# A change to a kernel

A Trainium2 kernel in raw Bass. Each change is traced through the code before it is run; then its result is given, and at the end why.

## The inputs

From the reference program:

~~~python
kernel_name = 'mk_conv_preact_d4_conv_nhwc256_r4_b1da8f'
~~~

The reference program's inputs, by name, type and shape:

~~~text
x: float32 [2, 64, 64, 64]
L0_conv_gcn_weight: float32 [256, 256]
L0_conv_gcn_bias: float32 [256]
L0_conv_gcn_qw: float32 [64, 256]
L0_conv_gcn_qb: float32 [64]
L0_conv_gcn_kw: float32 [64, 256]
L0_conv_gcn_kb: float32 [64]
L0_conv_gcn_vw: float32 [256, 256]
L0_conv_gcn_vb: float32 [256]
L0_conv_qw: float32 [64, 256]
L0_conv_qb: float32 [64]
L0_conv_kw: float32 [64, 256]
L0_conv_kb: float32 [64]
L0_conv_vw: float32 [256, 256]
L0_conv_vb: float32 [256]
L1_conv_W_in: float32 [256, 64]
L1_conv_W_conv: float32 [128, 1, 4]
L1_conv_b_conv: float32 [128]
L1_conv_W_xproj: float32 [36, 128]
L1_conv_W_dt: float32 [128, 4]
L1_conv_b_dt: float32 [128]
L1_conv_A_log: float32 [128, 16]
L1_conv_D_param: float32 [128]
L1_conv_W_out: float32 [64, 128]
L1_conv_gamma: float32 [64]
L1_conv_beta: float32 [64]
L2_conv_t_norm_w: float32 [2, 64]
L2_conv_t_Win: float32 [2, 64, 296]
L2_conv_t_Wconv: float32 [2, 160, 4]
L2_conv_t_bconv: float32 [2, 160]
L2_conv_t_dt_bias: float32 [2, 8]
L2_conv_t_A_log: float32 [2, 8]
L2_conv_t_D: float32 [2, 8]
L2_conv_t_gn_w: float32 [2, 128]
L2_conv_t_Wout: float32 [2, 128, 64]
L2_conv_b_norm_w: float32 [2, 64]
L2_conv_b_Win: float32 [2, 64, 296]
L2_conv_b_Wconv: float32 [2, 160, 4]
L2_conv_b_bconv: float32 [2, 160]
L2_conv_b_dt_bias: float32 [2, 8]
L2_conv_b_A_log: float32 [2, 8]
L2_conv_b_D: float32 [2, 8]
L2_conv_b_gn_w: float32 [2, 128]
L2_conv_b_Wout: float32 [2, 128, 64]
L3_conv_t_norm_w: float32 [2, 64]
L3_conv_t_Win: float32 [2, 64, 296]
L3_conv_t_Wconv: float32 [2, 160, 4]
L3_conv_t_bconv: float32 [2, 160]
L3_conv_t_dt_bias: float32 [2, 8]
L3_conv_t_A_log: float32 [2, 8]
L3_conv_t_D: float32 [2, 8]
L3_conv_t_gn_w: float32 [2, 128]
L3_conv_t_Wout: float32 [2, 128, 64]
L3_conv_b_norm_w: float32 [2, 64]
L3_conv_b_Win: float32 [2, 64, 296]
L3_conv_b_Wconv: float32 [2, 160, 4]
L3_conv_b_bconv: float32 [2, 160]
L3_conv_b_dt_bias: float32 [2, 8]
L3_conv_b_A_log: float32 [2, 8]
L3_conv_b_D: float32 [2, 8]
L3_conv_b_gn_w: float32 [2, 128]
L3_conv_b_Wout: float32 [2, 128, 64]
~~~

## The kernel

This version passes the check below. Parts that the changes do not touch are left out, as marked.

~~~python
from contextlib import ExitStack
import concourse.bass as bass
from concourse import mybir
F32 = mybir.dt.float32
BF16 = mybir.dt.bfloat16
ALU = mybir.AluOpType
ACT = mybir.ActivationFunctionType
AX = mybir.AxisListType
NB, L, CH = 2, 64, 64
P = NB * CH
TOK = L * L
BANK = 512
NCHUNK = TOK // BANK
NGROUP = L // 8
NH, HP, NS = 8, 16, 16
PADL = L + 3
S1 = 16
J1 = 4
NK1 = L // J1
SEQ1 = NB * J1
WORK = 6400
LAST1 = S1 + 2
LN_EXP = "natural_log_exp_and_others"
TANH_EXP = "exp_and_others"
LOG1P = (2.00000000788, 0.666663159351, 0.400248537234, 0.279614188352, 0.281746572615)
CONST_COLS = [("ident", 128), ("mean64", 128), ("pair", 128), ("ssum", 128), ("diag2", 64), ("toward", 64), ("stack", 64),
              ("restart", 512), ("dec_rhs", 512), ("dec_lhs", 128), ("thirds", 3), ("means", 48), ("pick0", 128), ("pick1", 128), ("two", 1), ("mask16", 16), ("maskbc", 16), ("ones", 128), ("eps6", 1), ("eps6x4", 1), ("eps5", 1),
              ("interp", 512), ("wy", 64)]
CALL_COLS = [("wx", 128), ("cxa", 128), ("cxb", 128), ("wbc", 128), ("cbca", 128), ("cbcb", 128),
# ... lines 30 to 35 left out
def width(cols):
    return sum(n for _, n in cols)
def spans(cols):
    at, out = 0, {}
    for name, n in cols:
        out[name] = (at, at + n)
        at += n
    return out
def program(nc, x, consts, pool_sel, state_sel, l0w, l1w, callw, out):
    ctx = ExitStack()
    with ctx:
        sems = {}
        def sb(name, cols):
            return ctx.enter_context(nc.sbuf_tensor(name, [128, cols], F32))[:, :]
        def sg(name):
            if name not in sems:
                sems[name] = ctx.enter_context(nc.semaphore(name))
            return sems[name]
        class Order:
            def __init__(self, eng, name, base=0):
                self.eng, self.name, self.base, self.n = eng, name, base, 0
            def __call__(self, ins):
                self.n += 1
                ins.then_inc(sg(self.name), 1)
                self.eng.wait_ge(sg(self.name), self.base + self.n)
        bank = [ctx.enter_context(nc.psum_tensor(f"bank{i}", [128, BANK], F32))[:, :] for i in range(8)]
        X = sb("X", TOK)
        Y = sb("Y", TOK)
        XP = sb("XP", 1 + L * PADL + 7)
        XN = XP[:, 0:TOK]
        Z2 = sb("Z2", 2 * TOK)
        O = sb("O", TOK)
        SS = sb("SS", TOK)
        SQ = sb("SQ", TOK)
# ... lines 70 to 76 left out
        def C(name, parts=128):
            a, b = Cs[name]
            return cst[0:parts, a:b]
# ... lines 80 to 83 left out
        def group_of(t3, direction, g):
            if direction == 0:
                return t3[:, :, 8 * g:8 * g + 8].rearrange("p i j -> p j i")
            return t3[:, 8 * g:8 * g + 8, :]
        def grid(t):
            return t.rearrange("p (q l) -> p q l", l=L)
        def xn_group(g):
            return XP3[:, 8 * g:8 * g + 8, 3:3 + L]
        NAMES = "MGC"
        kept = nc.dram_tensor("decays_kept", (3, 384, 512), BF16, kind="Internal").ap()
        squares = [O[:, BANK * h:BANK * h + BANK] for h in range(2)]
        gate, grown = O[:, 1024:1536], O[:, 1536:2048]
        SEQS = 8 * PADL
        X2 = [work[:, 1024 * i:1024 * i + 1024] for i in range(2)]
        XS = [[work[:, 2048 + SEQS * (2 * i + b):2048 + SEQS * (2 * i + b + 1)] for b in range(2)] for i in range(2)]
        BB = work[:, 4192:4704]
        LHS = [work[:, 5216 + 512 * i:5728 + 512 * i].bitcast(BF16) for i in range(2)]
        RHS = [SS[:, 2048 * i:2048 * i + 2048].bitcast(BF16) for i in range(2)]
        SPLITS = {name: extra[:, 768 * i:768 * i + 768].bitcast(BF16) for i, name in enumerate(NAMES)}
        SPLIT = {name: [extra[:, 256 * (3 * i + j):256 * (3 * i + j) + 256].bitcast(BF16) for j in range(3)]
                 for i, name in enumerate(NAMES)}
        C2 = extra[:, 2304:2816]
        TX, TBC = SQ[:, 0:512], SQ[:, 512:1024]
        GM = [SQ[:, 1024 + 512 * i:1536 + 512 * i] for i in range(2)]
        MM = [SQ[:, 2048 + 512 * i:2560 + 512 * i] for i in range(3)]
        DK = [SQ[:, 3584:4096], O[:, 2048:2560], O[:, 2560:3072]]
        wide = [4, 5, 7, 0, 1, 6, 3, 2]
        DT, dte, dtr, dty = (O[:, 512 * i:512 * i + 512] for i in range(4))
        dG, dH, dL, dC = (O[:, 2048 + 512 * i:2560 + 512 * i] for i in range(4))
        dM, rest_M, rest_G, rest_C = (SQ[:, 2048 + 512 * i:2560 + 512 * i] for i in range(4))
        token_scale, biased = dC, dL
        source, left_over = {"M": dM, "G": dG, "C": dC}, {"M": rest_M, "G": rest_G, "C": rest_C}
        z_banks = [4, 5, 7, 0, 4, 5, 7, 0, 4, 5, 7, 4, 5, 7, 4, 5]
        def folded(c):
            FW = FW2[c % 2]
            wx = [FW[:, 128 * t:128 * t + 128] for t in range(2)]
            wbc = [FW[:, 256 + 128 * t:384 + 128 * t] for t in range(2)]
            wog = [FW[:, 512 + 128 * h:640 + 128 * h] for h in range(2)]
            bias = [FW[:, 1600 + 64 * i:1664 + 64 * i].bitcast(BF16) for i in range(2)]
            return (wx, wbc, wog, FW[:, 768:1280], FW[:, 1280:1536].bitcast(BF16), bias, FW[:, 1728:1856],
                    small[:, 56 + c % 2:57 + c % 2])
        def weights_dt(c):
            return FW2[c % 2][:, 1856:1904]
        ones_b = FW2[0][:, 1536:1600].bitcast(BF16)
        expA = small[:, 16:17]
        w0, w1 = Y[:, 0:width(L0_COLS)], Y[:, 2320:2320 + width(L1_COLS)]
        assert width(L0_COLS) <= 2320 and 2320 + width(L1_COLS) <= TOK
        poolS, stateS = Z2[:, 0:2048], Z2[:, 2048:2048 + 4096]
        selBC = Z2[:, 6144:8192].bitcast(BF16)
        parts = [work[:, a:a + 256].bitcast(BF16) for a in (2560, 5632)]
        dt1, u1, z1 = ([SQ[:, a:a + 512], work[:, b:b + 512]] for a, b in ((3584, 3584), (2048, 4096), (2560, 4608)))
        rest = work[:, 3072:3584]
        hs = [Z2[:, 512 * i:512 * i + 512] for i in range(4)]
        c_copy = [Z2[:, 2048 + 512 * i:2560 + 512 * i] for i in range(4)]
        hc = [Y[:, 512 * i:512 * i + 512] for i in range(4)]
        st = SQ[:, 0:SEQ1 * PADL].rearrange("p (s l) -> p s l", l=PADL)
        def W0(name, parts=128):
            a, b = W0s[name]
            return w0[0:parts, a:b]
        def W1(name, parts=128):
            a, b = W1s[name]
            return w1[0:parts, a:b]
        x_tok = x.rearrange("b i j c -> b (i j) c")
        out_tok = out.rearrange("b i j c -> b (i j) c")
        Otok = O.rearrange("p (t b c) -> p t b c", b=2, c=64)
        ctx.enter_context(nc.allow_non_contiguous_dma("token-major rows of 64 channels"))
        block = ctx.enter_context(nc.Block())
        def rounds(eng, mod_pre, call, mod_post):
            for m in range(2):
                mod_pre(m)
                for n in range(2):
                    for d in range(2):
                        call(m, n, d, m * 4 + n * 2 + d)
                mod_post(m)
        def every(tau, period, offset, count, last=None):
            if last is not None and tau == last:
                return count - 1
            i, r = divmod(tau - offset, period)
            return i if r == 0 and 0 <= i < count - (last is not None) else None
        LAST, FIRST = L + 6, -9
        def kept_rows(name, g, b):
            return kept[NAMES.index(name), 48 * g + 24 * b:48 * g + 24 * b + 24, :]
        def decay_rows(eng, g, k, name):
            for b in range(NB):
                eng.dma_start(LHS[g % 2][32 * k + 6:32 * k + 30, :].rearrange("p (u b l) -> p u b l", b=2, l=L)[
                    :, :, b, :], kept_rows(name, g, b).rearrange("p (u l) -> p u l", l=L)).then_inc(
                        sg(f"decay_rows{g % 2}"), 16)
        def decay_cols(eng, g, k, name):
            for b in range(NB):
                at = 32 * k + 3 * b
                eng.dma_start(RHS[g % 2][at:at + 3, :].rearrange("j (h n) -> j h n", h=8),
                              kept_rows(name, g, b).rearrange("(h j) n -> j h n", j=3)).then_inc(
                    sg(f"decay_cols{g % 2}"), 16)
        def out_bank(g):
            return 7 if g < NGROUP - 1 else 6
        def z_at(i):
            return slice(TOK * (i % 2) + BANK * (i // 2), TOK * (i % 2) + BANK * (i // 2) + BANK)
        def z_due(tau):
            m, r = divmod(tau, 8)
            return 2 * m + (r == 4) if r in (2, 4) and 0 <= m < 8 else None
        def multiplied_by_dve(u):
            return (u - 1) % 8 in (7, 0, 4)
        def multiplied_until(u):
            return len([w for w in range(u + 1) if multiplied_by_dve(w)])
        def exponents_until(u):
            return u + 1 - multiplied_until(u)
        ABS_DVE = 24
        def taken_by_dve(u):
            return (u - 3) % 8 in (7, 0, 3)
        RH, RC = 4, 4
        def slots_of_states(slot, front):
            for s in range(S1):
                front(s, 0)
            for t in range(-2, NK1 * S1 + 5):
                slot(t)
        def next_front(t):
            return t // S1 + 1 if 0 <= t and t // S1 + 1 < NK1 else None
        def y_value(m, n, d):
            return m * 5 + n * 2 + d + 1
        @block.sync
        def _(sp):
            sp.dma_start(cst, consts).then_inc(sg("constants_loaded"), 16)
            for b in range(NB):
                sp.dma_start(Otok[:, :, b, :], x_tok[b].rearrange("(t p) c -> p t c", p=128)).then_inc(
                    sg("x_loaded"), 16)
            sp.dma_start(w0, l0w).then_inc(sg("stage0_weights_loaded"), 16)
            sp.dma_start(poolS, pool_sel).then_inc(sg("stage0_weights_loaded"), 16)
            sp.dma_start(w1, l1w).then_inc(sg("stage1_weights_loaded"), 16)
            sp.dma_start(stateS, state_sel).then_inc(sg("stage1_weights_loaded"), 16)
            for d in range(2):
                sp.dma_start(raws[d], callw[d]).then_inc(sg(f"block_weights_loaded{d}"), 16)
            def call(m, n, d, c):
                def rows_of_x(g):
                    sp.wait_ge(sg("normed"), c * 8 + g + 1)
                    if g >= 2:
                        sp.wait_ge(sg("x_projected"), c * 16 + 2 * (g - 1))
                        sp.wait_ge(sg("bc_projected"), c * 8 + g - 1)
                    a = SEQS * g
                    for b in range(NB):
                        own, dst = XP[64 * b:64 * b + 64, :], XS[g % 2][b]
                        sp.dma_start(dst[0:64, :], own[:, a + 1:a + 1 + SEQS]).then_inc(sg(f"x_rows{g % 2}"), 16)
                        sp.dma_start(dst[64:128, :], own[:, a:a + SEQS]).then_inc(sg(f"x_rows{g % 2}"), 16)
                def keep(name):
                    sp.wait_ge(sg(f"split_{name}"), c + 1)
                    sp.dma_start(kept[NAMES.index(name)].rearrange("(p j) n -> p (j n)", j=3), SPLITS[name]).then_inc(
                        sg(f"stored_{name}"), 16)
                def rows_of_decay(g):
                    if g >= 2:
                        sp.wait_ge(sg("decay_logs"), c * L + 8 * (g - 1))
                    decay_rows(sp, g, 0, "M")
                    decay_cols(sp, g, 0, "M")
                    decay_cols(sp, g, 1, "G")
                    decay_rows(sp, g, 1, "C")
                rows_of_x(0)
                rows_of_x(1)
                sp.wait_ge(sg("zeroed"), 1)
                keep("M")
# ... lines 241 to 266 left out
        def _(pe):
            mm, tr = nc.tensor.matmul, nc.tensor.transpose
            def groupnorm(g):
                pe.wait_ge(sg("gn_sum"), g + 1)
                mm(bank[7][:, 0:1], C("pair"), small[:, 0:1], start=True, stop=True).then_inc(sg("gn_mean"), 1)
                pe.wait_ge(sg("gn_square"), g + 1)
                mm(bank[7][:, 8:9], C("pair"), small[:, 2:3], start=True, stop=True).then_inc(sg("gn_var"), 1)
            def turn_in():
                pe.wait_ge(sg("constants_loaded"), 16)
                pe.wait_ge(sg("x_loaded"), 32)
                for k in range(8):
                    for t in range(4):
                        a = BANK * k + 128 * t
                        last = tr(bank[k][:, 128 * t:128 * t + 128], O[:, a:a + 128], ident)
                    last.then_inc(sg("in_turned"), 1)
            def turn_out():
                pe.wait_ge(sg("x_final"), 1)
                for k in range(8):
                    for t in range(4):
                        a = BANK * k + 128 * t
                        last = tr(bank[k][:, 128 * t:128 * t + 128], X[:, a:a + 128], ident)
                    last.then_inc(sg("out_in_psum"), 1)
            def stage0():
                def need(name):
                    pe.wait_ge(sg("stage0_dve"), DVE0.index(name) + 1)
                def done(ins):
                    ins.then_inc(sg("stage0_pe"), 1)
# ... lines 294 to 341 left out
                              xpT[:, 128 * hf:128 * hf + 128], start=(hf == 0), stop=(hf == 1))
                done(last)
                need("key")
                done(mm(bank[3][:, 0:16], SQ[0:64, 1728:1856], SQ[0:64, 1712:1728], start=True, stop=True))
                need("e2")
                done(tr(bank[4][0:16, 0:128], SQ[:, 1856:1872], ident))
                for hf in range(2):
                    mm(bank[5][0:16, 0:256], xpos[:, 16 * hf:16 * hf + 16], W0("v")[:, 256 * hf:256 * hf + 256],
                       start=(hf == 0), stop=False)
                done(mm(bank[5][0:16, 0:256], C("ones", 1)[:, 0:16], W0("vb", 1), start=False, stop=True))
                need("val")
                done(mm(bank[6][:, 0:256], SQ[0:16, 1888:2016], SQ[0:16, 2016:2272], start=True, stop=True))
                need("y")
                for hlo in range(4):
                    last = mm(bank[hlo // 2][:, 256 * (hlo % 2):256 * (hlo % 2) + 256],
                              C("interp")[:, 128 * hlo:128 * hlo + 128], SQ[:, 2272:2528], start=True, stop=True)
                done(last)
            def stage1():
                pe.wait_ge(sg("stage1_weights_loaded"), 32)
                xd, yz = SQ[:, 3072:3584], work[:, 1024:1536]
                pe.wait_ge(sg("s1_selectors"), 1)
                def front(s, f):
                    par = f % 2
                    if s == 0:
                        pe.wait_ge(sg("s1_staged"), 4 * f + 4)
                        mm(bank[0], W1("winx_a"), st[:, :, 3:3 + L], start=True, stop=False)
                        mm(bank[0], W1("winx_b"), st[:, :, 1:1 + L], start=False, stop=True).then_inc(
                            sg("s1_front_x"), 1)
                    if s == 4:
                        pe.wait_ge(sg("s1_u"), f + 1)
                        mm(bank[0], W1("wxp"), u1[par], start=True, stop=True).then_inc(sg("s1_dbl"), 1)
                    if s == 5:
                        if f >= 2:
                            pe.wait_ge(sg("s1_stored"), f - 1)
                        mm(bank[1], W1("wz"), st[:, :, 3:3 + L], start=True, stop=True).then_inc(
                            sg("s1_front_z"), 1)
                    if s == 8:
                        pe.wait_ge(sg("s1_xd"), f + 1)
                        pe.wait_ge(sg("s1_z"), f + 1)
                        mm(bank[1], W1("wdt")[96:128, :], xd[96:128, :], start=True, stop=True,
                           tile_position=(96, 0)).then_inc(sg("s1_dtp"), 1)
                def slot(t):
                    k, s = t // S1, t % S1
                    tb, ta = t + 2, t - 3
                    if tb < NK1 * S1:
                        part = parts[(tb // S1) % 2][0:96, :]
                        if tb % S1 == 0:
                            pe.wait_ge(sg("s1_split"), tb // S1 + 1)
                            pe.wait_ge(sg("s1_split_mid"), tb // S1 + 1)
                        if tb >= 2:
                            pe.wait_ge(sg("s1_dbu"), tb - 1)
                        one = 128 * (tb % S1)
                        mm(bank[4 + tb % 2], selBC[0:96, one:one + 128], part, start=True, stop=True).then_inc(
                            sg("s1_B"), 1)
                        if tb >= 1:
                            pe.wait_ge(sg("s1_c_copied"), tb)
                        mm(bank[6], selBC[0:96, 2048 + one:2176 + one], part, start=True, stop=True).then_inc(
                            sg("s1_C"), 1)
                    if next_front(t) is not None:
                        front(s, next_front(t))
                    if 0 <= ta < NK1 * S1:
                        pe.wait_ge(sg("s1_hc"), ta + 1)
                        if ta % S1 == 0 and ta >= S1:
                            pe.wait_ge(sg("s1_total"), ta // S1)
                        mm(bank[7], ident, hc[ta % 4], start=(ta % S1 == 0), stop=(ta % S1 == S1 - 1),
                           skip_group_check=True).then_inc(sg("s1_acc"), 1)
                    if k >= 1 and s == 4:
                        pe.wait_ge(sg("s1_gated"), k)
                        for b in range(NB):
                            last = mm(bank[1][64 * b:64 * b + 64, 0:256], W1("wout"), yz[:, 256 * b:256 * b + 256],
                                      start=True, stop=True)
                        last.then_inc(sg("s1_out"), 1)
                slots_of_states(slot, front)
                pe.wait_ge(sg("s1_stored"), NK1)
                for ch in range(NCHUNK):
                    mm(bank[ch], C("mean64"), O[:, BANK * ch:BANK * ch + BANK], start=True,
                       stop=True).then_inc(sg("ln_mean"), 1)
                for ch in range(NCHUNK):
                    pe.wait_ge(sg("ln_square"), ch + 1)
                    mm(bank[ch], C("mean64"), SQ[:, BANK * ch:BANK * ch + BANK], start=True,
                       stop=True).then_inc(sg("ln_var"), 1)
            def call(m, n, d, c):
                raw = raws[d]
                def W(name):
                    a, b = Ws[name]
                    return raw[:, a:b]
                (wxa, wxb), wbc, wog, Dhalf, bias_x, _, _, _ = folded(c)
                pe.wait_ge(sg("folded"), c + 1)
                pe.wait_ge(sg("y_ready"), y_value(m, n, d))
                order8 = (0, 2, 4, 6, 1, 3, 5, 7)
                for g in order8:
                    j, x_ = 32 * (g // 2), g % 2
                    mm(bank[2][j:j + 32, :], weights_dt(c)[:, 16 - 16 * x_:48 - 16 * x_], group_of(Y3, d, g),
                       start=(x_ == 0), stop=(x_ == 1), tile_position=(0, j), skip_group_check=True)
                for g in order8:
                    j, x_ = 32 * (g // 2), g % 2
                    pe.wait_ge(sg(f"squared{x_}"), c * 4 + g // 2 + 1)
                    last = mm(bank[3][j:j + 32, :], C("means")[:, 16 - 16 * x_:48 - 16 * x_],
                              SQ[:, BANK * g:BANK * g + BANK], start=(x_ == 0), stop=(x_ == 1),
                              tile_position=(0, j), skip_group_check=True)
# ... lines 442 to 450 left out
                def z(i):
                    pe.wait_ge(sg("normed"), c * NCHUNK + max(i // 2 + 1, min(i + 1, 4)))
                    earlier = [w for w in range(i) if z_banks[w] == z_banks[i]]
                    if earlier:
                        pe.wait_ge(sg("z_copied"), c * 16 + earlier[-1] + 1)
                    mm(bank[z_banks[i]], W(f"wz{i % 2}"), xn_group(i // 2), start=True, stop=True).then_inc(
                        sg("z_psum"), 1)
# ... lines 458 to 485 left out
                def scores(g):
                    pe.wait_ge(sg("bc_ready"), c * 8 + g + 1)
                    for u in range(8):
                        for b in range(NB):
                            h, a = slice(32 * b, 32 * b + 32), slice(64 * u, 64 * u + 64)
                            last = mm(bank[6][64 * b:64 * b + 64, a], BB[h, a], C2[h, a], start=True, stop=True,
                                      tile_position=(32 * b, 64 * b), skip_group_check=True)
                    last.then_inc(sg("scored"), 1)
                def decay_matmul(u, k):
                    r = (u // 8) % 2
                    a = L * (u % 8)
                    h = slice(32 * k, 32 * k + 32)
                    cols = RHS[r].rearrange("p (h n) -> p h n", h=8)[:, :, a:a + L]
                    return mm(bank[u % 3], LHS[r][h, 2 * a:2 * a + 128], cols[h, :, :], start=(k == 0), stop=(k == 1),
                              tile_position=(32 * k, 0), skip_group_check=True)
# ... lines 501 to 512 left out
                def decay_logs(u):
                    by = [w for w in range(u + 1) if taken_by_dve(w) == taken_by_dve(u)]
                    pe.wait_ge(sg(("abs_by_act", "abs_by_dve")[taken_by_dve(u)]),
                               c * (L - ABS_DVE, ABS_DVE)[taken_by_dve(u)] + len(by))
                    decay_matmul(u, 1).then_inc(sg("decay_logs"), 1)
# ... lines 518 to 580 left out
            stage0()
            groupnorm(1)
            stage1()
            rounds(pe, lambda m: groupnorm(m + 2), call, lambda m: None)
            turn_out()
        @block.scalar
        def _(act):
            A = nc.scalar.activation
            def groupnorm(g):
                act.wait_ge(sg("gn_centre"), g + 1)
                A(SQ, X, ACT.Square, bias=small[:, 1:2], accum_out=small[:, 2:3]).then_inc(sg("gn_square"), 1)
                act.wait_ge(sg("gn_var"), g + 1)
                A(small[:, 3:4], bank[7][:, 8:9], ACT.Ln, bias=C("eps5")).then_inc(sg("gn_log"), 1)
                act.wait_ge(sg("gn_log"), g + 1)
                A(small[:, 4:5], small[:, 3:4], ACT.Exp, scale=-0.5).then_inc(sg("gn_scale"), 1)
            def softplus_exp(prefix, v, e, r, base, bias):
                act.wait_ge(sg(prefix + "_added"), base + 1)
                A(e, v, ACT.Abs, bias=bias).then_inc(sg(prefix + "_abs"), 1)
                act.wait_ge(sg(prefix + "_abs"), base + 1)
                A(e, e, ACT.Exp, scale=-1.0).then_inc(sg(prefix + "_e"), 1)
                act.wait_ge(sg(prefix + "_e"), base + 1)
                A(r, e, ACT.Ln, bias=C("two")).then_inc(sg(prefix + "_log"), 1)
                act.wait_ge(sg(prefix + "_log"), base + 1)
                A(r, r, ACT.Exp, scale=-1.0).then_inc(sg(prefix + "_exp"), 1)
            act.wait_ge(sg("constants_loaded"), 16)
            for k in range(1, 8, 2):
                act.wait_ge(sg("in_turned"), k + 1)
                A(X[:, BANK * k:BANK * k + BANK], bank[k], ACT.Copy).then_inc(sg("x_placed"), 1)
            groupnorm(0)
            act.wait_ge(sg("stage0_dve"), DVE0.index("neg") + 1)
            A(SQ[0:16, 1344:1360], SQ[0:16, 1344:1360], ACT.Exp, bias=small[0:16, 9:10],
              accum_out=small[0:16, 10:11]).then_inc(sg("stage0_act"), 1)
            act.wait_ge(sg("stage0_dve"), DVE0.index("neg2") + 1)
            A(SQ[:, 1856:1872], SQ[:, 1856:1872], ACT.Exp, bias=small[:, 13:14],
              accum_out=small[:, 14:15]).then_inc(sg("stage0_act"), 1)
            groupnorm(1)
            act.wait_ge(sg("stage1_weights_loaded"), 32)
            negA, hb = small[:, 32:48], small[:, 48:49]
            act.wait_ge(sg("s1_alog"), 1)
            A(negA, negA, ACT.Exp).then_inc(sg("s1_expA"), 1)
            act.wait_ge(sg("s1_consts"), 1)
            vv, t, xd = SQ[:, 1024:1536], SQ[:, 1536:2048], SQ[:, 3072:3584]
            w0_, w1_ = SS[:, 0:512], SS[:, 512:1024]
            dA = [bank[2 + i].rearrange("p (s l) -> p s l", l=L) for i in range(2)]
            def stage(f, tp, b):
                cols = XN3[:, :, f * J1:f * J1 + J1].rearrange("p i j -> p j i")
                A(st[64 * tp:64 * tp + 64, J1 * b:J1 * b + J1, 3 + tp:3 + L],
                  cols[64 * b:64 * b + 64, :, 0:L - tp], ACT.Copy).then_inc(sg("s1_staged"), 1)
            def front(s, f):
                par = f % 2
                if s == 1:
                    act.wait_ge(sg("s1_front_x"), f + 1)
                    A(t, bank[0], ACT.Tanh, bias=hb, scale=0.5).then_inc(sg("s1_tanh_x"), 1)
                if s == 2:
                    act.wait_ge(sg("s1_tanh_x"), f + 1)
                    A(bank[0], bank[0], ACT.Identity, bias=hb, scale=0.5).then_inc(sg("s1_half_x"), 1)
                if s == 5:
                    act.wait_ge(sg("s1_dbl"), f + 1)
                    A(xd[96:128, :], bank[0][96:128, :], ACT.Copy).then_inc(sg("s1_xd"), 1)
                    A(parts[par][0:96, :], bank[0][0:96, :], ACT.Copy).then_inc(sg("s1_split_high"), 1)
                if s == 6:
                    act.wait_ge(sg("s1_front_z"), f + 1)
                    A(w0_, bank[1], ACT.Tanh, scale=0.5).then_inc(sg("s1_tanh_z"), 1)
                if s == 7:
                    act.wait_ge(sg("s1_rest"), f + 1)
                    A(parts[par][0:64, :], rest[0:64, :], ACT.Copy).then_inc(sg("s1_split_mid"), 1)
                if s in (8, 12, 14, 15) and f + 1 < NK1:
                    i = (8, 12, 14, 15).index(s)
                    stage(f + 1, i // 2, i % 2)
                if s == 9:
                    nc.scalar.preload_act_table_set(LN_EXP)
                    act.wait_ge(sg("s1_dtp"), f + 1)
                    A(dt1[par], bank[1], ACT.Identity, bias=W1("bdt")).then_inc(sg("s1dt_added"), 1)
                if s == 10:
                    act.wait_ge(sg("s1dt_added"), f + 1)
                    A(w0_, dt1[par], ACT.Abs).then_inc(sg("s1dt_abs"), 1)
                    act.wait_ge(sg("s1dt_abs"), f + 1)
                    A(w0_, w0_, ACT.Exp, scale=-1.0).then_inc(sg("s1dt_e"), 1)
                if s == 11:
                    act.wait_ge(sg("s1dt_e"), f + 1)
                    A(w1_, w0_, ACT.Ln, bias=C("two")).then_inc(sg("s1dt_log"), 1)
                    act.wait_ge(sg("s1dt_log"), f + 1)
                    A(bank[0], w1_, ACT.Exp, scale=-1.0).then_inc(sg("s1dt_exp"), 1)
                if s == 13:
                    act.wait_ge(sg("s1dt_ratio"), f + 1)
                    A(bank[1], bank[0], ACT.Square).then_inc(sg("s1dt_square"), 1)
            def slot(t_):
                k, s = t_ // S1, t_ % S1
                te = t_ + 2
                if te < NK1 * S1:
                    act.wait_ge(sg("s1_C"), te + 1)
                    if te >= 4:
                        act.wait_ge(sg("s1_hc"), te - 3)
                    A(c_copy[te % 4], bank[6], ACT.Copy).then_inc(sg("s1_c_copied"), 1)
                    if te % S1 == 0:
                        act.wait_ge(sg("s1dt_ready"), te // S1 + 1)
                    if te >= 2:
                        act.wait_ge(sg("s1_h"), te - 1)
                    A(dA[te % 2][:, :, 1:L], dt1[(te // S1) % 2].rearrange("p (s l) -> p s l", l=L)[:, :, 1:L],
                      ACT.Exp, scale=negA[:, te % S1:te % S1 + 1]).then_inc(sg("s1_dA"), 1)
                if next_front(t_) is not None:
                    front(s, next_front(t_))
                if k >= 1 and s == 4:
                    act.wait_ge(sg("s1_out"), k)
                    A(O3[:, :, (k - 1) * J1:k * J1].rearrange("p i j -> p j i"),
                      bank[1][:, 0:256].rearrange("p (j i) -> p j i", i=L), ACT.Copy).then_inc(sg("s1_stored"), 1)
            for i in range(4):
                stage(0, i // 2, i % 2)
            slots_of_states(slot, front)
            chunks = [slice(BANK * ch, BANK * ch + BANK) for ch in range(NCHUNK)]
            for ch, at in enumerate(chunks):
                act.wait_ge(sg("ln_centred"), ch + 1)
                A(SQ[:, at], O[:, at], ACT.Square).then_inc(sg("ln_square"), 1)
            for ch, at in enumerate(chunks):
                act.wait_ge(sg("ln_var"), ch + 1)
                A(SS[:, at], bank[ch], ACT.Ln, bias=C("eps5")).then_inc(sg("ln_log"), 1)
                act.wait_ge(sg("ln_log"), ch + 1)
                A(SS[:, at], SS[:, at], ACT.Exp, scale=-0.5).then_inc(sg("ln_scale"), 1)
            def call(m, n, d, c):
                raw = raws[d]
                def W(name):
                    a, b = Ws[name]
                    return raw[:, a:b]
                if c == 0:
                    nc.scalar.preload_act_table_set(LN_EXP)
                act.wait_ge(sg(f"block_weights_loaded{d}"), (m * 2 + n) * 16 + 16)
                A(expA, W("alog"), ACT.Exp).then_inc(sg("expA_ready"), 1)
                act.wait_ge(sg("y_ready"), y_value(m, n, d))
                for g in range(0, NGROUP, 2):
                    A(grid(SQ[:, BANK * g:BANK * g + BANK]), group_of(Y3, d, g), ACT.Square).then_inc(
                        sg("squared0"), 1)
                act.wait_ge(sg("norm_ms"), c + 1)
                A(token_scale, bank[3], ACT.Ln, bias=C("eps6")).then_inc(sg("norm_log"), 1)
                act.wait_ge(sg("norm_log"), c + 1)
                A(token_scale, token_scale, ACT.Exp, scale=-0.5).then_inc(sg("norm_scale"), 1)
                softplus_exp("dt", DT, dte, dtr, c, W("bdt"))
                def copy_z(i):
                    act.wait_ge(sg("z_psum"), c * 16 + i + 1)
                    A(Z2[:, z_at(i)], bank[z_banks[i]], ACT.Copy).then_inc(sg("z_copied"), 1)
                def round_high(name):
                    act.wait_ge(sg(f"source_{name}"), c + 1)
                    A(SPLIT[name][0], source[name], ACT.Copy).then_inc(sg(f"high_{name}"), 1)
                def round_mid(name):
                    act.wait_ge(sg(f"rest_{name}"), c + 1)
                    A(SPLIT[name][1], left_over[name], ACT.Copy).then_inc(sg(f"mid_{name}"), 1)
                for i in range(6):
                    copy_z(i)
# ... lines 728 to 737 left out
                def tanh_x(k):
                    act.wait_ge(sg("x_projected"), c * 16 + k + 1)
                    if k >= 1:
                        act.wait_ge(sg("x_ready"), c * 16 + k)
                    A(TX, bank[3], ACT.Tanh, scale=0.5).then_inc(sg("x_tanh"), 1)
                def tanh_bc(g):
                    act.wait_ge(sg("bc_projected"), c * 8 + g + 1)
                    if g >= 1:
                        act.wait_ge(sg("bc_ready"), c * 8 + g)
                    A(TBC, bank[6], ACT.Tanh, bias=hbbc, scale=0.5).then_inc(sg("bc_tanh"), 1)
                    act.wait_ge(sg("bc_tanh"), c * 8 + g + 1)
                    A(bank[6], bank[6], ACT.Identity, bias=W("bbc")).then_inc(sg("bc_biased"), 1)
# ... lines 750 to 805 left out
            for k in range(1, 8, 2):
                act.wait_ge(sg("out_in_psum"), k + 1)
                A(O[:, BANK * k:BANK * k + BANK], bank[k], ACT.Copy).then_inc(sg("out_turned"), 1)
        @block.gpsimd
        def _(pool):
            g = nc.gpsimd
            pool.wait_ge(sg("constants_loaded"), 16)
            for t_ in range(NK1 * S1):
                pool.wait_ge(sg("s1_h"), t_ + 1)
                pool.wait_ge(sg("s1_c_copied"), t_ + 1)
                if t_ >= 4:
                    pool.wait_ge(sg("s1_acc"), t_ - 3)
                g.tensor_tensor(hc[t_ % 4], hs[t_ % 4], c_copy[t_ % 4], ALU.mult).then_inc(sg("s1_hc"), 1)
            pool.wait_ge(sg("s1_out"), NK1)
            g.memset(XP, 0.0)
            g.memset(X2[0], 0.0)
# ... lines 822 to 851 left out
        def _(dve):
# ... lines 853 to 857 left out
            def groupnorm(g, dst, ready):
                v.tensor_reduce(small[:, 0:1], X, AX.X, ALU.add).then_inc(sg("gn_sum"), 1)
                dve.wait_ge(sg("gn_mean"), g + 1)
                v.tensor_scalar(small[:, 1:2], bank[7][:, 0:1], -1.0, None, ALU.mult).then_inc(sg("gn_centre"), 1)
                dve.wait_ge(sg("gn_scale"), g + 1)
                v.tensor_scalar(dst, X, small[:, 1:2], small[:, 4:5], ALU.add, ALU.mult).then_inc(sg(ready), 1)
            groupnorm(0, XN, "xn0")
            n0 = [0]
            def done(ins, name):
                assert DVE0[n0[0]] == name
                n0[0] += 1
                ins.then_inc(sg("stage0_dve"), 1)
            def pe_did(name):
                dve.wait_ge(sg("stage0_pe"), PE0.index(name) + 1)
            def did(name):
                dve.wait_ge(sg("stage0_dve"), DVE0.index(name) + 1)
# ... lines 874 to 912 left out
            pe_did("query")
            done(v.tensor_scalar(SQ[0:64, 1712:1728], bank[1][0:64, 0:16], W0("qb", 64), None, ALU.add), "query")
            pe_did("key")
            done(v.tensor_scalar(SQ[0:64, 1728:1856], bank[2][0:64, 0:128], W0("kb", 64), None, ALU.add), "key")
            pe_did("at")
            softmax(SQ[:, 1856:1872], bank[3][:, 0:16], C("maskbc"), 12, ("at", "neg2", "e2", "exp2"))
            pe_did("atT")
            done(v.tensor_copy(SQ[0:16, 1888:2016], bank[4][0:16, 0:128]), "atT")
            pe_did("val")
            done(v.tensor_copy(SQ[0:16, 2016:2272], bank[5][0:16, 0:256]), "val")
            pe_did("y")
            done(v.tensor_copy(SQ[:, 2272:2528], bank[6][:, 0:256]), "y")
            pe_did("z")
            Z = SS[:, 0:1024].rearrange("p (i h) -> p i h", h=16)
            D = SS[:, 1024:2048].rearrange("p (i h) -> p i h", h=16)
            Zv = SS[:, 0:1024].rearrange("p (n h) -> p n h", h=4)
            for hlo in range(4):
                last = v.tensor_copy(Zv[:, :, hlo], bank[hlo // 2][:, 256 * (hlo % 2):256 * (hlo % 2) + 256])
            done(last, "z")
            did("z")
            order(v.tensor_tensor(D[:, :, 0:15], Z[:, :, 1:16], Z[:, :, 0:15], ALU.subtract))
            up = O3[:, :, 0:63].rearrange("p i (a r) -> p i a r", a=3)
            wy = C("wy")[:, 0:63].rearrange("p (a r) -> p a r", a=3)
            D5 = D[:, :, 0:15].rearrange("p i (a k) -> p i a k", a=3)
            Z5 = Z[:, :, 0:15].rearrange("p i (a k) -> p i a k", a=3)
            dve.wait_ge(sg("in_turned"), 8)
            for k in range(5):
                rs = [r for r in range(21) if 5 * r // 21 == k]
                a, b = rs[0], rs[-1] + 1
                for ph in range(3):
                    d_ = D5[:, :, ph, k].unsqueeze(2).broadcast_to([128, L, b - a])
                    z_ = Z5[:, :, ph, k].unsqueeze(2).broadcast_to([128, L, b - a])
                    w_ = wy[:, ph, a:b].unsqueeze(1).broadcast_to([128, L, b - a])
                    order(v.tensor_tensor(up[:, :, ph, a:b], d_, w_, ALU.mult))
                    order(v.tensor_tensor(up[:, :, ph, a:b], up[:, :, ph, a:b], z_, ALU.add))
            order(v.tensor_copy(O3[:, :, 63:64], Z[:, :, 15:16]))
            order(v.tensor_tensor(X, X, O, ALU.add))
            groupnorm(1, XN, "xn1")
            dve.wait_ge(sg("xn1"), 1)
            dve.wait_ge(sg("stage1_weights_loaded"), 32)
            negA, hb = small[:, 32:48], small[:, 48:49]
            vv, t, total = SQ[:, 1024:1536], SQ[:, 1536:2048], work[:, 0:512]
            w0_, w1_, w2_, dtu = (SS[:, 512 * i:512 * i + 512] for i in range(4))
            dbu = [SS[:, 3072 + 512 * i:3584 + 512 * i] for i in range(2)]
            yz = work[:, 1024:1536]
            order = Order(dve, "s1_setup")
            v.tensor_scalar(negA, W1("alog"), 80.0, None, ALU.min).then_inc(sg("s1_alog"), 1)
            dve.wait_ge(sg("s1_expA"), 1)
            order(v.tensor_scalar(negA, negA, -1.0, None, ALU.mult))
            order(v.tensor_tensor(W1("winx_b"), W1("winx_a"), W1("wcb"), ALU.mult))
            order(v.tensor_tensor(W1("winx_a"), W1("winx_a"), W1("wca"), ALU.mult))
            v.tensor_copy(selBC, stateS).then_inc(sg("s1_selectors"), 1)
            v.memset(SQ[:, 0:SEQ1 * PADL], 0.0)
            v.memset(bank[2], 0.0)
            v.memset(bank[3], 0.0).then_inc(sg("s1_cleared"), 1)
            order(v.tensor_scalar(hb, W1("bconv"), 0.5, None, ALU.mult))
            v.tensor_scalar(small[:, 49:50], hb, 1.0, None, ALU.mult).then_inc(sg("s1_consts"), 1)
            def softplus(k, x, e, r, y, order):
                if k == 0:
                    order(v.tensor_tensor(r, r, e, ALU.mult))
                elif k == 1:
                    order(v.tensor_tensor(y, r, r, ALU.mult))
                elif k == 2:
                    order(v.tensor_scalar(e, y, LOG1P[4], None, ALU.mult))
                elif k < 6:
                    order(v.scalar_tensor_tensor(e, e, LOG1P[6 - k], y, ALU.add, ALU.mult))
                elif k == 6:
                    order(v.scalar_tensor_tensor(e, e, LOG1P[0], r, ALU.add, ALU.mult))
                else:
                    order(v.scalar_tensor_tensor(x, x, 0.0, e, ALU.max, ALU.add))
            def front(s, f):
                par = f % 2
                if s == 3:
                    dve.wait_ge(sg("s1_half_x"), f + 1)
                    v.scalar_tensor_tensor(u1[par], t, 1.0, bank[0], ALU.add, ALU.mult).then_inc(sg("s1_u"), 1)
                if s == 7:
                    dve.wait_ge(sg("s1_tanh_z"), f + 1)
                    v.scalar_tensor_tensor(z1[par], w0_, 1.0, bank[1], ALU.add, ALU.mult).then_inc(sg("s1_z"), 1)
                if s == 6:
                    dve.wait_ge(sg("s1_split_high"), f + 1)
                    v.tensor_tensor(rest[0:64, :], bank[0][0:64, :], parts[par][0:64, :], ALU.subtract).then_inc(
                        sg("s1_rest"), 1)
                if s == 8:
                    dve.wait_ge(sg("s1_split_mid"), f + 1)
                    v.tensor_tensor(parts[par][0:32, :], rest[0:32, :], parts[par][0:32, :], ALU.subtract).then_inc(
                        sg("s1_split"), 1)
                if s == 12:
                    dve.wait_ge(sg("s1dt_exp"), f + 1)
                    v.tensor_tensor(bank[0], bank[0], w0_, ALU.mult).then_inc(sg("s1dt_ratio"), 1)
                order = Order(dve, "s1_order", f * 6 + (2 if s == 15 else 0))
                if s == 14:
                    dve.wait_ge(sg("s1dt_square"), f + 1)
                    softplus(2, dt1[par], w0_, bank[0], bank[1], order)
                    softplus(3, dt1[par], w0_, bank[0], bank[1], order)
                if s == 15:
                    softplus(4, dt1[par], w0_, bank[0], bank[1], order)
                    softplus(5, dt1[par], w0_, bank[0], bank[1], order)
                    order(v.scalar_tensor_tensor(bank[1], w0_, LOG1P[0], bank[0], ALU.add, ALU.mult))
                    order(v.scalar_tensor_tensor(dt1[par], dt1[par], 0.0, bank[1], ALU.max, ALU.add))
                    v.tensor_tensor(dtu, dt1[par], u1[par], ALU.mult).then_inc(sg("s1dt_ready"), 1)
            def weigh(t_):
                dve.wait_ge(sg("s1_B"), t_ + 1)
                if t_ >= 2:
                    dve.wait_ge(sg("s1_h"), t_ - 1)
                if t_ % S1 == 0:
                    dve.wait_ge(sg("s1dt_ready"), t_ // S1 + 1)
                v.tensor_tensor(dbu[t_ % 2], dtu, bank[4 + t_ % 2], ALU.mult).then_inc(sg("s1_dbu"), 1)
            def scan(t_):
                dve.wait_ge(sg("s1_dbu"), t_ + 1)
                dve.wait_ge(sg("s1_dA"), t_ + 1)
                if t_ >= 4:
                    dve.wait_ge(sg("s1_hc"), t_ - 3)
                v.tensor_tensor_scan(hs[t_ % 4], bank[2 + t_ % 2], dbu[t_ % 2], 0.0, ALU.mult, ALU.add).then_inc(
                    sg("s1_h"), 1)
            def read_out(k):
                dve.wait_ge(sg("s1_acc"), k * S1 + S1)
                if k + 1 < NK1:
                    dve.wait_ge(sg("s1dt_ready"), k + 2)
                v.scalar_tensor_tensor(bank[1], u1[k % 2], W1("dp"), bank[7], ALU.mult, ALU.add).then_inc(
                    sg("s1_total"), 1)
                dve.wait_ge(sg("s1_total"), k + 1)
                v.scalar_tensor_tensor(yz, bank[1], 0.5, z1[k % 2], ALU.mult, ALU.mult).then_inc(sg("s1_gated"), 1)
            def slot(t_):
                k, s = t_ // S1, t_ % S1
                if t_ == -1:
                    weigh(0)
                if 0 <= t_ < NK1 * S1:
                    if s != S1 - 1:
                        weigh(t_ + 1)
                    scan(t_)
                    if k >= 1 and s == 3:
                        read_out(k - 1)
                    if next_front(t_) is not None:
                        front(s, next_front(t_))
                    if s == S1 - 1 and t_ + 1 < NK1 * S1:
                        weigh(t_ + 1)
                if t_ == NK1 * S1 + 3:
                    read_out(k - 1)
            slots_of_states(slot, front)
            chunks = [slice(BANK * ch, BANK * ch + BANK) for ch in range(NCHUNK)]
            for ch, at in enumerate(chunks):
                dve.wait_ge(sg("ln_mean"), ch + 1)
                v.tensor_tensor(O[:, at], O[:, at], bank[ch], ALU.subtract).then_inc(sg("ln_centred"), 1)
            dve.wait_ge(sg("ln_centred"), NCHUNK)
            order = Order(dve, "ln_order")
            for ch, at in enumerate(chunks):
                dve.wait_ge(sg("ln_scale"), ch + 1)
                order(v.scalar_tensor_tensor(O[:, at], O[:, at], W1("gamma"), SS[:, at], ALU.mult, ALU.mult))
                order(v.scalar_tensor_tensor(X[:, at], O[:, at], W1("beta"), X[:, at], ALU.add, ALU.add))
            v.memset(small[:, 59:60], 0.0).then_inc(sg("ln_done"), 1)
            def fold(c, piece):
                def W(name):
                    a, b = Ws[name]
                    return raws[c % 2][:, a:b]
                wx, wbc, wog, Dhalf, bias_x, (bias_hi, bias_mid), bias_rest, hbbc = folded(c)
                bx, third = W("bx")[0:32, :], [C("thirds")[0:32, j:j + 1] for j in range(3)]
# ... lines 1069 to 1105 left out
                def W(name):
                    a, b = Ws[name]
                    return raw[:, a:b]
# ... lines 1109 to 1118 left out
                def normalise(g):
                    dve.wait_ge(sg("norm_wide"), c * NCHUNK + (g + 1))
                    v.scalar_tensor_tensor(xn_group(g), group_of(Y3, d, g), W("nw"), grid(bank[wide[g]]), ALU.mult,
                                           ALU.mult).then_inc(sg("normed"), 1)
                for g in range(4):
                    normalise(g)
                def fold_ahead(*pieces):
                    for piece in pieces:
                        if c + 1 < 8:
                            fold(c + 1, piece)
# ... lines 1129 to 1140 left out
                def take_high(name):
                    dve.wait_ge(sg(f"high_{name}"), c + 1)
                    v.tensor_tensor(left_over[name], source[name], SPLIT[name][0], ALU.subtract).then_inc(
                        sg(f"rest_{name}"), 1)
                def take_mid(name):
                    dve.wait_ge(sg(f"mid_{name}"), c + 1)
                    v.tensor_tensor(SPLIT[name][2], left_over[name], SPLIT[name][1], ALU.subtract).then_inc(
                        sg(f"split_{name}"), 1)
# ... lines 1149 to 1171 left out
                def gate_z(i):
                    dve.wait_ge(sg("z_tanh"), c * 16 + (i + 1))
                    v.scalar_tensor_tensor(Z2[:, z_at(i)], bank[7], 1.0, Z2[:, z_at(i)], ALU.add, ALU.mult).then_inc(
                        sg("z_ready"), 1)
                def gate_b(g):
                    dve.wait_ge(sg("bc_biased"), c * 8 + g + 1)
                    if g >= 1:
                        dve.wait_ge(sg("scored"), c * 8 + g)
                    v.scalar_tensor_tensor(BB[0:64, :], TBC[0:64, :], 1.0, bank[6][0:64, :], ALU.add, ALU.mult)
                def gate_c(g):
                    v.scalar_tensor_tensor(C2[0:64, :], TBC[64:128, :], 1.0, bank[6][64:128, :], ALU.add,
                                           ALU.mult).then_inc(sg("bc_ready"), 1)
                def scale_scores(g):
                    dve.wait_ge(sg("scored"), c * 8 + g + 1)
                    if g >= 2:
                        dve.wait_ge(sg("mixed"), c * L + 8 * (g - 1))
                    v.tensor_tensor(grid(GM[g % 2]), grid(bank[6]), C("diag2").unsqueeze(1).broadcast_to([128, 8, L]),
                                    ALU.mult).then_inc(sg("gm_ready"), 1)
                def gate_y(k):
                    dve.wait_ge(sg("y_psum"), c * L + 4 * k + 4)
                    dve.wait_ge(sg("z_ready"), c * 16 + 2 * (k // 2) + 2)
                    z = Z2.rearrange("p (h n) -> p h n", h=2)[:, :, 256 * k:256 * k + 256]
                    v.tensor_tensor(z, bank[4 + k % 2].rearrange("p (h n) -> p h n", h=2), z, ALU.mult).then_inc(
                        sg("gated"), 1)
                def scale_out(g):
                    dve.wait_ge(sg("out_psum"), c * 8 + g + 1)
                    dve.wait_ge(sg("gate_scale"), c * 8 + g + 1)
                    if g >= 1:
                        dve.wait_ge(sg("grown"), c * 8 + g)
                    v.tensor_tensor(grown, bank[out_bank(g)], gate, ALU.mult).then_inc(sg("scaled"), 1)
                def grow(g):
                    dve.wait_ge(sg("scaled"), c * 8 + g + 1)
                    yq = group_of(Y3, d, g)
                    v.tensor_tensor(yq, yq, grid(grown), ALU.add).then_inc(sg("grown"), 1)
                def gate_bc(g):
                    gate_b(g)
                    gate_c(g)
# ... lines 1209 to 1246 left out
            def entry(m):
                groupnorm(m + 2, Y, "y_ready")
            def leave(m):
                v.tensor_tensor(X, X, Y, ALU.add).then_inc(sg("x_added"), 1)
                dve.wait_ge(sg("x_added"), m + 1)
# ... lines 1252 to 1329 left out
def _halves(wt):
    import numpy as np
    return np.concatenate([wt[0:128], wt[128:256]], axis=1)
# ... lines 1333 to 1363 left out
def _block(norm_w, Win, Wconv, bconv, dt_bias, A_log, D, gn_w, Wout):
# ... lines 1365 to 1368 left out
    def pair(k0, k1, row):
        return np.concatenate([np.broadcast_to(row[k0], (64, row.shape[1])),
                               np.broadcast_to(row[k1], (64, row.shape[1]))])
# ... lines 1372 to 1393 left out
    g["wdt"], g["bdt"] = wdt.reshape(128, 48), np.tile(dt_bias, 16)
    g["alog"], g["dh"] = np.tile(A_log, 16), np.broadcast_to(D, (128, 8))
# ... lines 1396 to 1399 left out
def kernel(**inputs):
# ... lines 1401 to 1415 left out
    args = [nc.dram_tensor(k, v.shape, mybir.dt.float32, kind="ExternalInput").ap() for k, v in arrays.items()]
    out = nc.dram_tensor("out", (2, 64, 64, 64), mybir.dt.float32, kind="ExternalOutput").ap()
# ... lines 1418 to 1421 left out
~~~

## The check

Each version is built for the chip and then run in the instruction-level simulator with its race detector on. The run must end, and the outputs must be finite and agree with the reference within bounds. A version can fail by a data race, a semaphore race, a deadlock, NaN or inf, wrong values, a read of memory that it has not written, or a refusal by the build. The simulator fills memory that was never written with NaN and refuses most reads of bytes that still belong to an earlier tile.

## Change 1, to the kernel above

~~~diff
--- before.py
+++ after.py
@@ -136,6 +136,7 @@
         hs = [Z2[:, 512 * i:512 * i + 512] for i in range(4)]
         c_copy = [Z2[:, 2048 + 512 * i:2560 + 512 * i] for i in range(4)]
         hc = [Y[:, 512 * i:512 * i + 512] for i in range(4)]
+        decay1 = [SS[:, 3072 + 512 * i:3584 + 512 * i] for i in range(2)]
         st = SQ[:, 0:SEQ1 * PADL].rearrange("p (s l) -> p s l", l=PADL)
         def W0(name, parts=128):
             a, b = W0s[name]
@@ -190,11 +191,11 @@
         ABS_DVE = 24
         def taken_by_dve(u):
             return (u - 3) % 8 in (7, 0, 3)
-        RH, RC = 4, 4
+        B_BANKS, C_BANKS = (4, 5, 2), (6, 3)
         def slots_of_states(slot, front):
             for s in range(S1):
                 front(s, 0)
-            for t in range(-2, NK1 * S1 + 5):
+            for t in range(-3, NK1 * S1 + 5):
                 slot(t)
         def next_front(t):
             return t // S1 + 1 if 0 <= t and t // S1 + 1 < NK1 else None
@@ -382,20 +383,20 @@
                            tile_position=(96, 0)).then_inc(sg("s1_dtp"), 1)
                 def slot(t):
                     k, s = t // S1, t % S1
-                    tb, ta = t + 2, t - 3
+                    tb, ta = t + 3, t - 3
                     if tb < NK1 * S1:
                         part = parts[(tb // S1) % 2][0:96, :]
                         if tb % S1 == 0:
                             pe.wait_ge(sg("s1_split"), tb // S1 + 1)
                             pe.wait_ge(sg("s1_split_mid"), tb // S1 + 1)
+                        if tb >= 3:
+                            pe.wait_ge(sg("s1_h"), tb - 2)
+                        one = 128 * (tb % S1)
+                        mm(bank[B_BANKS[tb % 3]], selBC[0:96, one:one + 128], part, start=True, stop=True).then_inc(
+                            sg("s1_B"), 1)
                         if tb >= 2:
-                            pe.wait_ge(sg("s1_dbu"), tb - 1)
-                        one = 128 * (tb % S1)
-                        mm(bank[4 + tb % 2], selBC[0:96, one:one + 128], part, start=True, stop=True).then_inc(
-                            sg("s1_B"), 1)
-                        if tb >= 1:
-                            pe.wait_ge(sg("s1_c_copied"), tb)
-                        mm(bank[6], selBC[0:96, 2048 + one:2176 + one], part, start=True, stop=True).then_inc(
+                            pe.wait_ge(sg("s1_c_copied"), tb - 1)
+                        mm(bank[C_BANKS[tb % 2]], selBC[0:96, 2048 + one:2176 + one], part, start=True, stop=True).then_inc(
                             sg("s1_C"), 1)
                     if next_front(t) is not None:
                         front(s, next_front(t))
@@ -621,7 +622,7 @@
             act.wait_ge(sg("s1_consts"), 1)
             vv, t, xd = SQ[:, 1024:1536], SQ[:, 1536:2048], SQ[:, 3072:3584]
             w0_, w1_ = SS[:, 0:512], SS[:, 512:1024]
-            dA = [bank[2 + i].rearrange("p (s l) -> p s l", l=L) for i in range(2)]
+            dA = [decay1[i].rearrange("p (s l) -> p s l", l=L) for i in range(2)]
             def stage(f, tp, b):
                 cols = XN3[:, :, f * J1:f * J1 + J1].rearrange("p i j -> p j i")
                 A(st[64 * tp:64 * tp + 64, J1 * b:J1 * b + J1, 3 + tp:3 + L],
@@ -667,11 +668,11 @@
             def slot(t_):
                 k, s = t_ // S1, t_ % S1
                 te = t_ + 2
-                if te < NK1 * S1:
+                if 0 <= te < NK1 * S1:
                     act.wait_ge(sg("s1_C"), te + 1)
                     if te >= 4:
                         act.wait_ge(sg("s1_hc"), te - 3)
-                    A(c_copy[te % 4], bank[6], ACT.Copy).then_inc(sg("s1_c_copied"), 1)
+                    A(c_copy[te % 4], bank[C_BANKS[te % 2]], ACT.Copy).then_inc(sg("s1_c_copied"), 1)
                     if te % S1 == 0:
                         act.wait_ge(sg("s1dt_ready"), te // S1 + 1)
                     if te >= 2:
@@ -953,7 +954,6 @@
             negA, hb = small[:, 32:48], small[:, 48:49]
             vv, t, total = SQ[:, 1024:1536], SQ[:, 1536:2048], work[:, 0:512]
             w0_, w1_, w2_, dtu = (SS[:, 512 * i:512 * i + 512] for i in range(4))
-            dbu = [SS[:, 3072 + 512 * i:3584 + 512 * i] for i in range(2)]
             yz = work[:, 1024:1536]
             order = Order(dve, "s1_setup")
             v.tensor_scalar(negA, W1("alog"), 80.0, None, ALU.min).then_inc(sg("s1_alog"), 1)
@@ -963,8 +963,8 @@
             order(v.tensor_tensor(W1("winx_a"), W1("winx_a"), W1("wca"), ALU.mult))
             v.tensor_copy(selBC, stateS).then_inc(sg("s1_selectors"), 1)
             v.memset(SQ[:, 0:SEQ1 * PADL], 0.0)
-            v.memset(bank[2], 0.0)
-            v.memset(bank[3], 0.0).then_inc(sg("s1_cleared"), 1)
+            v.memset(decay1[0], 0.0)
+            v.memset(decay1[1], 0.0).then_inc(sg("s1_cleared"), 1)
             order(v.tensor_scalar(hb, W1("bconv"), 0.5, None, ALU.mult))
             v.tensor_scalar(small[:, 49:50], hb, 1.0, None, ALU.mult).then_inc(sg("s1_consts"), 1)
             def softplus(k, x, e, r, y, order):
@@ -1012,17 +1012,15 @@
                     v.tensor_tensor(dtu, dt1[par], u1[par], ALU.mult).then_inc(sg("s1dt_ready"), 1)
             def weigh(t_):
                 dve.wait_ge(sg("s1_B"), t_ + 1)
-                if t_ >= 2:
-                    dve.wait_ge(sg("s1_h"), t_ - 1)
                 if t_ % S1 == 0:
                     dve.wait_ge(sg("s1dt_ready"), t_ // S1 + 1)
-                v.tensor_tensor(dbu[t_ % 2], dtu, bank[4 + t_ % 2], ALU.mult).then_inc(sg("s1_dbu"), 1)
+                v.tensor_tensor(bank[B_BANKS[t_ % 3]], dtu, bank[B_BANKS[t_ % 3]], ALU.mult).then_inc(sg("s1_dbu"), 1)
             def scan(t_):
                 dve.wait_ge(sg("s1_dbu"), t_ + 1)
                 dve.wait_ge(sg("s1_dA"), t_ + 1)
                 if t_ >= 4:
                     dve.wait_ge(sg("s1_hc"), t_ - 3)
-                v.tensor_tensor_scan(hs[t_ % 4], bank[2 + t_ % 2], dbu[t_ % 2], 0.0, ALU.mult, ALU.add).then_inc(
+                v.tensor_tensor_scan(hs[t_ % 4], decay1[t_ % 2], bank[B_BANKS[t_ % 3]], 0.0, ALU.mult, ALU.add).then_inc(
                     sg("s1_h"), 1)
             def read_out(k):
                 dve.wait_ge(sg("s1_acc"), k * S1 + S1)
~~~

### Trace

1. Hunks in order.
 - `decay1` is a new name for SS[:, 3072:3584] and SS[:, 3584:4096].
 - `RH, RC` is replaced by `B_BANKS = (4, 5, 2)` and `C_BANKS = (6, 3)`. The slot loop starts at -3 instead of -2.
 - PE: `tb = t + 3`. B goes to three banks behind `s1_h >= tb - 2`. C goes to two banks behind `s1_c_copied >= tb - 1`.
 - ACT: `dA` moves from banks 2/3 to `decay1`. The guard becomes `0 <= te`. The copy reads `C_BANKS[te % 2]`.
 - DVE: `dbu` is gone. The memsets go to `decay1`. `weigh` works in place in the B bank without its `s1_h` wait. `scan` reads `decay1` and the B bank.

2. Loop start. At t=-3, PE has tb=0, ACT has te=-1 (skipped by `0 <= te`), and DVE does nothing. `next_front` gives None, and k=-1 blocks the `k >= 1` parts. At t=-2, PE issues B1/C1 and ACT copies C0. At t=-1, PE issues B2/C2 and DVE runs `weigh(0)`. The last B is tb=63 at t=60. Each engine still issues 64 of everything.

3. Does PE overwrite a B bank still in use? B3 goes to bank 4 and waits `s1_h >= 1`, which is scan(0), the last reader of bank 4. In the middle, B20 (bank 2) waits `s1_h >= 18`, which is scan(17), and 17 % 3 = 2. Last, B63 (bank 4) waits for 61, which is scan(60), and 60 % 3 = 0. At that moment DVE can be in weigh(t+1) or scan(t+1), on bank (t+1) % 3, while PE writes t % 3. The banks differ, so there is no collision. `weigh` also writes the bank, but scan of the same index follows it behind `s1_dbu >= t_ + 1`, so `s1_h` covers that write too.

4. Does weigh lose protection with its `s1_h` wait removed? That wait guarded the SBUF `dbu` slot. The slot is now the PSUM bank, and `s1_B >= t_ + 1` implies PE had already waited for scan(t-3). The write-then-read between weigh and scan keeps its semaphore, which the Trainium skill asks for even on one Vector queue. `dtu` is rewritten in front s=15 of slot 16f-1, after scan(16f-1) waited `s1_dbu >= 16f`, so its last reader has finished.

5. C banks. C2 (bank 6) waits `s1_c_copied >= 1`, which is copy 0. C3 (bank 3) waits for 2, which is copy 1. C63 (bank 3) waits for 62, which is copy 61, also an odd index. ACT may read bank 3 while PE writes bank 6, and the reverse. The copy waits `s1_C >= te + 1`. Parity agrees on both engines.

6. Operand legality. `weigh` reads `dtu` (SBUF) and one bank and writes fp32 to PSUM. `scan` reads `decay1` (SBUF) and one bank. The Trainium skill (PSUM) says a second PSUM tensor input on VectorE reads as zeros; moving the decay to SBUF avoids exactly that, leaving one each. The matmuls write one full fp32 bank with start and stop both true. ACT writing SBUF is ordinary.

7. Who owns SS 3072:4096? `w0_`, `w1_`, `w2_` and `dtu` end at 2048. Stage 0's printed Z and D also end at 2048. `dbu` held 3072:4096 and is deleted, with no remaining use in the printed lines. The LN phase writes SS only after PE waited `s1_stored >= 4`, which lies downstream of every scan. The pool clears start after `s1_out >= 4`, likewise downstream.

8. Column 0 of each 64-long segment: `dA[...][:, :, 1:L]` never writes it, and it must be zero to restart the recurrence. Both memsets cover all 512 columns of each half. ACT's first dA follows `s1_consts >= 1`, an increment on a DVE operation after the memsets and after an `order` wait. Later dA writes leave column 0 untouched. Is `decay1` overwritten early? dA(te) waits `s1_h >= te - 1`, which is scan(te-2), the same half.

9. Banks 2 and 3 before their first matmul. The key and softmax reads of stage 0 precede `need("e2")` and later needs on PE; `s1_selectors` comes later still. No DVE memset touches these banks now. At the end, LN matmuls write banks 2 and 3: PE has waited `s1_hc >= 64`, hc(63) needs scan(63) and copy 63, so all readers are finished.

10. Deadlock: PE slot t now waits for scan(t).
 - scan(t) needs weigh(t), hence B(t) from PE slot t-3, and dA(t) from ACT slot t-2, which needs C(t), also PE slot t-3. It needs hc(t-4), which needs acc(t-8) from PE slot t-5.
 - In DVE slot t, weigh(t+1) comes first, except when s is 15, and needs B(t+1) from PE slot t-2.
 - ACT slot t needs C(t+2) from PE slot t-1.
 All point backward.

11. Block edges. At t=14, ACT waits `s1dt_ready >= 2`, produced by DVE front s=15 in slot 15. scan(15) needs dA(15) from ACT slot 13, and s=14 needs the square from ACT slot 13. PE slot 15 needs scan(15) and copy 16, and copy 16 precedes the ready wait on ACT. At t=19, scan(19) runs before `read_out(0)`, so PE passes its B wait. `read_out(0)` needs acc(15) from PE slot 18, then acc(16) takes `s1_total`. The output at t=20 feeds ACT slot 20, whose C22 came from PE slot 19. The last read_out at t=67 needs acc(63) from PE slot 66.

12. `parts` lookahead. PE reads parts[1] at tb=16, t=13, and `s1_split >= 2` comes from DVE slot 8. Its overwrite by ACT for f=3 at t=37 follows `s1_dbl` from PE slot 36, past tb=31 at PE slot 28. There is also front f=1 at PE t=0 overwriting bank 0: PE has just waited scan(0), later on DVE than front s=15 of f=0, so the softplus uses of banks 0 and 1 are finished. In slot 16 the wait is scan(16), again after front s=15.

13. Left-out lines touch stage 0, `_stage1` packing and the calls; a hidden use of `RH`, `RC` or `dbu` cannot be checked and is not assumed. Numerically, the products stay fp32 in both places.

14. Weighing: no failure followed from any step. The riskiest new access is PE's write of B(tb) into a bank that DVE multiplies and scans in place; `pe.wait_ge(sg("s1_h"), tb - 2)` closes it with period three. The forecast is a pass.

Verdict before the run: it passes the check (chance of passing: 90 in 100).

### Result

The version passed the check.

## Why change 1 passed

A near version failed with a data race:

~~~text
PsumBankConflict: PSUM bank conflict (core 0): Activation READ(bank3) and the earlier PE WRITE(bank3) both use PSUM bank 3, partitions 0-31, and nothing orders them: the earlier instruction is PE instruction #105 and engine Activation is only synchronized with PE instructions through #101.
Prior Instruction I-1250 :  PE Matmult out=[dt.float32@bank3_set:[[512, 128], [1, 512]]] in=[dt.bfloat16@work_set+5120:[[12800, 96], [1, 512]], dt.bfloat16@Z2_set+14464:[[16384, 96], [1, 128]]] start_tensor_calc=True stop_tensor_calc=True tile_size=(128, 128) tile_position=(0, 0)  update:S[s1_C]++1
[cut]
~~~

From that version to this one:

~~~diff
--- before.py
+++ after.py
@@ -669,5 +669,5 @@
                 k, s = t_ // S1, t_ % S1
                 te = t_ + 2
-                if te < NK1 * S1:
+                if 0 <= te < NK1 * S1:
                     act.wait_ge(sg("s1_C"), te + 1)
                     if te >= 4:
~~~

The easiest place to break is the new first trip. `for t in range(-3, NK1 * S1 + 5)` gives ACT `te = -1` at t=-3. The guard `if 0 <= te < NK1 * S1:` skips that trip, so ACT's first copy is index 0, after `s1_C >= 1`.

The near version lacks `0 <= te`. There `act.wait_ge(sg("s1_C"), te + 1)` asks for 0 and holds nothing back, and `C_BANKS[-1 % 2]` is bank 3. The message names that READ(bank3) against PE #105. Its selector offset 14464 is 12288 + 2048 + 128, so #105 is C1. ACT was synchronized only through #101, which by the printed issue order is likely the `s1_dtp` matmul, four before C1.

The stray trip would also raise `s1_c_copied` and `s1_dA` one ahead, so C2 could overwrite bank 6 before copy 0 (not run).

The deciding rule, from the message and the Trainium skill's PSUM page, is that two engines on one bank and quadrant need an order. With the guard, the counts match: B(tb) waits for scan(tb-3), C(tb) for copy tb-2, and a scan has one PSUM input, its decay now being in SBUF. The pass in the simulator does not settle the chip.

The trace in hindsight. The forecast was right. Step 2 decided it, by noting that `te=-1` is "skipped by `0 <= te`"; it did not say what the stray trip would do, and step 14 ranked the B banks as riskier. The wait indices in steps 3, 5 and 10 recount correctly: B63 waits for 61, C63 for 62, and PE slot t for scan(t). The end counts are false, because `NK1 = L // J1` is 16 and there are 256 states, not 64. In step 2 the last B is tb=255 at t=252, and each engine issues 256. In steps 3 and 5, B63 and C63 are not the last: B255 waits for 253 (scan(252), bank 4) and C255 for 254 (copy 253, bank 3). In step 7 the waits are `s1_stored >= 16` and `s1_out >= 16`, in step 9 `s1_hc >= 256` with hc(255), and in step 11 the last read_out is at t=259 and needs acc(255) from PE slot 258. Step 3 also misplaces DVE: once scan(t) is done, it can already be in weigh(t+2), on bank (t+2) % 3, and weigh(t+1) follows scan(t) only when s is 15. The banks still differ from t % 3, and the ordering arguments hold with the larger counts. Step 13 left hidden uses of `RH`, `RC` and `dbu` open; the pass shows that none broke the build or this run. Step 9 rested partly on stage 0 lines that are left out, and the run reported no conflict there.

To carry over. When a shared slot loop is started earlier to deepen one engine's lookahead, compute every other engine's index on the new first trip: an index of -1 turns a wait for index + 1 into one that asks for 0 and always holds, and wraps its bank choice.
